# A change to a kernel

A Trainium2 kernel in Tile. Each change is traced through the code before it is run; then its result is given, and at the end why.

## The inputs

The reference program's inputs, by name, type and shape:

~~~text
x: float32 [2, 256, 256]
ctx_1024: float32 [2, 4096, 256]
mask_BxS2_bk0: bool [2, 4096]
mask_BxS2_ik0: int32 [2, 4096]
L0_xattn_Wq: float32 [256, 256]
L0_xattn_bq: float32 [256]
L0_xattn_Wk: float32 [256, 256]
L0_xattn_bk: float32 [256]
L0_xattn_Wv: float32 [256, 256]
L0_xattn_bv: float32 [256]
L0_xattn_Wo: float32 [256, 256]
L0_xattn_bo: float32 [256]
L0_attn_scale1: float32 [256]
L0_attn_scale2: float32 [256]
L0_attn_gamma: float32 [256]
L0_attn_qkv_w: float32 [768, 256]
L0_attn_proj_w: float32 [256, 256]
L0_attn_proj_b: float32 [256]
L0_attn_conv1_w: float32 [512, 256]
L0_attn_conv1_b: float32 [512]
L0_attn_conv2_w: float32 [256, 512]
L0_attn_conv2_b: float32 [256]
L0_ffn_w1_w: float32 [1024, 256]
L0_ffn_w1_s: float32 [1024]
L0_ffn_w2_w: float32 [1024, 256]
L0_ffn_w2_s: float32 [1024]
L0_ffn_h1_w: float32 [1024, 1024]
L0_ffn_h1_s: float32 [1024]
L0_ffn_h2_w: float32 [1024, 1024]
L0_ffn_h2_s: float32 [1024]
L0_ffn_w3_w: float32 [256, 1024]
L0_ffn_w3_s: float32 [256]
L1_xattn_Wq: float32 [256, 256]
L1_xattn_bq: float32 [256]
L1_xattn_Wk: float32 [256, 256]
L1_xattn_bk: float32 [256]
L1_xattn_Wv: float32 [256, 256]
L1_xattn_bv: float32 [256]
L1_attn_Wq: float32 [256, 256]
L1_attn_Wk: float32 [256, 256]
L1_attn_Wv: float32 [256, 256]
L1_attn_gamma: float32 [1]
L1_ffn_gate_w: float32 [8, 256]
L1_ffn_w_gate: float32 [8, 128, 256]
L1_ffn_w_up: float32 [8, 128, 256]
L1_ffn_w_down: float32 [8, 256, 128]
L2_xattn_Wq: float32 [256, 256]
L2_xattn_bq: float32 [256]
L2_xattn_Wk: float32 [256, 256]
L2_xattn_bk: float32 [256]
L2_xattn_Wv: float32 [256, 256]
L2_xattn_bv: float32 [256]
L2_attn_W_k: float32 [256, 256]
L2_attn_W_v: float32 [256, 256]
L2_attn_W_o: float32 [256, 256]
L2_ffn_router_w: float32 [256, 8]
L2_ffn_router_b: float32 [8]
L2_ffn_routed_w1: float32 [8, 256, 128]
L2_ffn_routed_w3: float32 [8, 256, 128]
L2_ffn_routed_w2: float32 [8, 128, 256]
L2_ffn_shared_w1: float32 [2, 256, 128]
L2_ffn_shared_w3: float32 [2, 256, 128]
L2_ffn_shared_w2: float32 [2, 128, 256]
L3_xattn_q_w: float32 [256, 256]
L3_xattn_q_b: float32 [256]
L3_xattn_k_w: float32 [256, 256]
L3_xattn_k_b: float32 [256]
L3_xattn_v_w: float32 [256, 256]
L3_xattn_v_b: float32 [256]
L3_attn_Wq: float32 [256, 256]
L3_attn_Wk: float32 [256, 256]
L3_attn_Wv: float32 [512, 256]
L3_attn_Wg: float32 [512, 256]
L3_attn_Wo: float32 [256, 512]
L3_attn_gnorm_w: float32 [128]
L3_ffn_wq: float32 [256, 256]
L3_ffn_bq: float32 [256]
L3_ffn_wk: float32 [256, 256]
L3_ffn_bk: float32 [256]
L3_ffn_wv: float32 [256, 256]
L3_ffn_bv: float32 [256]
L3_ffn_wo: float32 [256, 256]
L3_ffn_bo: float32 [256]
L3_ffn_ln1_g: float32 [256]
L3_ffn_ln1_b: float32 [256]
L3_ffn_ln2_g: float32 [256]
L3_ffn_ln2_b: float32 [256]
L3_ffn_wr: float32 [256, 8]
L3_ffn_w1: float32 [8, 256, 1024]
L3_ffn_b1: float32 [8, 1024]
L3_ffn_w2: float32 [8, 1024, 256]
L3_ffn_b2: float32 [8, 256]
~~~

## The kernel

This version passes the check below. Parts that the changes do not touch are left out, as marked.

~~~python
from contextlib import ExitStack
from functools import partial
import numpy as np
import concourse.bacc as bacc
import concourse.bass as bass
import concourse.tile as tile
from concourse import mybir
from concourse.bass_utils import run_bass_kernel_spmd
F32 = mybir.dt.float32
F32R = mybir.dt.float32r
BF16 = mybir.dt.bfloat16
U8 = mybir.dt.uint8
# ... lines 13 to 15 left out
AX = mybir.AxisListType
PSUM = bass.MemoryType.PSUM
DRAM = bass.MemoryType.DRAM
P = 128
B, S, D, L = 2, 256, 256, 4096
NTOK = B * S
NT = NTOK // P
QT = S // P
HEADS, HD = 16, 16
# ... lines 25 to 30 left out
STACK = 6 * HD
# ... lines 32 to 124 left out
    for i, parts in enumerate(SLOTS):
        at = 0
        for name, r, n, _ in parts:
# ... lines 128 to 175 left out
def _consts():
    p = np.arange(P)
    eye = np.eye(P, dtype=np.float32)
    tri = (p[:, None] <= p[None, :]).astype(np.float32)
    diag = (p[:, None] // HD == p[None, :] // HD).astype(np.float32)
    slot = np.broadcast_to(p.astype(np.float32), (P, P))
# ... lines 182 to 202 left out
    at, places = 0, {}
# ... lines 204 to 210 left out
def host_arrays(a):
    w = np.zeros((len(SLOTS), P, SLOT), np.float32)
    for i, parts in enumerate(SLOTS):
        at = 0
        for _, r, n, layout in parts:
# ... lines 216 to 221 left out
    ctx = a["ctx_1024"].reshape(B * L, D)
# ... lines 223 to 233 left out
def run(steps):
    for _ in steps:
        pass
class Pair:
# ... lines 238 to 241 left out
    def rearrange(self, *a, **k):
        return Pair(self.h.rearrange(*a, **k), self.l.rearrange(*a, **k))
    def to_broadcast(self, shape):
        return Pair(self.h.to_broadcast(shape), self.l.to_broadcast(shape))
class Weight:
    def __init__(self, k, name, cls="w"):
        self.k, self.cls = k, cls
        self.slot, self.at, self.r, self.n = PART_AT[name]
        self.got = {}
    def __call__(self, c, lo=0, hi=None):
        a, b = c * self.n + lo, c * self.n + (self.n if hi is None else hi)
        i = a // 512
        assert (b - 1) // 512 == i
        if i not in self.got:
            self.got[i] = self.k.load_weight(self.slot, self.at + i * 512, self.cls)
        return self.got[i][:, a - i * 512 : b - i * 512]
def f32(ap):
    return ap.bitcast(F32)
CLASSES = {
    "big": (4096, 12),
# ... lines 262 to 273 stand in the diff
        self.tc, self.nc, self.ins, self.out = tc, tc.nc, ins, out
        self.n = 0
        pool = lambda name, **k: ctx.enter_context(tc.tile_pool(name=name, **k))
        self.pools = {c: pool(c, bufs=n) for c, (_, n) in CLASSES.items()}
        self.fix = pool("fix", bufs=1)
        self.xp = pool("x", bufs=2)
        self.rowp = pool("row", bufs=3)
# ... lines 281 to 287 stand in the diff
        return pool.tile(shape, dt, tag=tag, name=f"{tag}_{self.n}", **k)
    def tile(self, cls, shape, dt=F32):
        assert int(np.prod(shape[1:])) * SIZE[dt] <= CLASSES[cls][0], (cls, shape)
        return self.t(self.pools[cls], shape, cls, dt)
    def small(self, shape, tag, dt=F32, **k):
        return self.t(self.sm, shape, tag, dt, **k)
# ... lines 294 to 312 stand in the diff
        return self.cols[:, at : at + n]
    def col_pair(self, name, i=0, n=1):
        at = COL_AT[name][0] + i
        return self.colp[:, at : at + n]
    def row(self, name, at=0, n=None):
        a, size = ROW_AT[name]
        n = n or size
        r = self.tile("t2", [P, n]) if n > 256 else self.t(self.rowp, [P, n], "row")
        load = self.nc.sync.dma_start(r, self.ins["rows"][0:1, a + at : a + at + n].to_broadcast([P, n]))
# ... lines 322 to 324 left out
    def const(self, name, dst=None, at=0, n=None):
# ... lines 326 to 328 left out
        load = self.nc.sync.dma_start(c, self.ins["consts"][:, a + at : a + at + n])
# ... lines 330 to 332 left out
    def after(self, inst, gate=None):
        gate = gate or self.gate
        self.tc.add_manual_dep(inst.ins, gate.ins.name, mybir.DependencyInfo(mybir.DependencyClass.Sync, mybir.DependencyReason.DATA), reason="not before its stage")
# ... lines 336 to 341 left out
    def split(self, dst, src, low=None):
        self.nc.scalar.copy(dst.h, src)
        (low or self.nc.gpsimd).tensor_tensor(dst.l, src, f32(dst.h), ALU.subtract)
    def split_v(self, dst, src):
        self.nc.vector.tensor_copy(dst.h, src)
        self.nc.gpsimd.tensor_tensor(dst.l, src, f32(dst.h), ALU.subtract)
    def split_ps(self, dst, ps, bias=None, scale=None):
        nc = self.nc
        if bias is not None:
            nc.scalar.activation(dst.h, ps, AF.Identity, bias=bias)
            nc.vector.scalar_tensor_tensor(dst.l, ps, bias, f32(dst.h), ALU.add, ALU.subtract)
        elif scale is not None:
            nc.scalar.activation(dst.h, ps, AF.Identity, scale=scale)
            nc.vector.scalar_tensor_tensor(dst.l, ps, scale, f32(dst.h), ALU.mult, ALU.subtract)
        else:
            nc.scalar.copy(dst.h, ps)
# ... lines 358 to 366 stand in the diff
    def proj_t(self, ps, w, xT, m):
        self.chain(ps, [(w(c, m * P, (m + 1) * P), x) for c, x in enumerate(xT)])
    def proj(self, ps, xT, t, w, lo=0, hi=None):
        self.chain(ps, [(x[:, t * P : (t + 1) * P], w(c, lo, hi)) for c, x in enumerate(xT)])
    def proj_both(self, xT, w):
        ps = self.psum2()
# ... lines 373 to 388 left out
        xn = self.tile("t2", [P, QT, D])
# ... lines 390 to 407 left out
                u = self.tile("t2", [P, 2, S])
# ... lines 409 to 420 left out
        ps = self.psum2()
# ... lines 422 to 429 left out
    def both(r):
        return r.unsqueeze(1).to_broadcast([P, 2, r.shape[1]])
    def new_x(self, b):
        return self.t(self.xp, [P, QT, D], f"x{b}")
    def add_row(self, x, row):
        xb = self.tile("t2", [P, QT, D])
        self.nc.gpsimd.tensor_tensor(xb, x, self.both(row), ALU.add)
        return xb
    def context_t(self, at):
        out = []
# ... lines 440 to 446 stand in the diff
        nc = self.nc
        xnT = self.normed_t(self.x[b])
        qT = self.proj_t_all(self.weight(f"{pre}.wq"), xnT, bias=f"{pre}.bq")
        qk = self.proj_t_all(self.weight(f"{pre}.wk"), qT, scale=scale)
        ps = self.psum()
        self.chain(ps[0:1, :S], [(self.col_pair(f"{pre}.bk", c), qT[c]) for c in range(2)])
        qrow = self.tile("t2", [1, S])
        nc.vector.tensor_scalar(qrow, ps[0:1, :S], scale, None, ALU.mult)
        ps = self.psum()
        for q in range(QT):
            nc.tensor.transpose(ps[:, q : q + 1], qrow[:, q * P : (q + 1) * P], self.eye[0:1, 0:1])
# ... lines 458 to 464 stand in the diff
        s = []
        for k in range(8):
            at = b * L + k * 512
            cT = self.context_t(at)
            if masked:
                gone = self.tile("t2", [P, 512], U8)
                nc.sync.dma_start(gone, self.ins["keep"][b : b + 1, k * 512 : (k + 1) * 512].to_broadcast([P, 512]))
                nc.vector.tensor_scalar(gone, gone, 0.0, None, ALU.is_equal)
# ... lines 473 to 479 stand in the diff
                    nc.scalar.activation(part, ps, AF.Identity, bias=qb[:, q : q + 1])
                    nc.vector.copy_predicated(part, gone, self.neg.to_broadcast([P, 512]))
# ... lines 482 to 509 stand in the diff
                at = (k + kk) % 4 * P
                for q in range(QT):
                    nc.tensor.transpose(ps[:, kk, q * P : (q + 1) * P], s[k // 8][q][:, k // 4 % 2, at : at + P], self.eye)
            pT = self.pair("pt").rearrange("p (k n) -> p k n", k=2)
            self.split_ps(pT, ps)
# ... lines 515 to 523 stand in the diff
            self.nc.vector.scalar_tensor_tensor(y[:, t, :], ps[:, t, :], ri[:, t : t + 1], xb[:, t, :], ALU.mult, ALU.add)
        self.x[b] = y
    def x_plain_out(self, b, pre, oT, ri):
        xb = self.add_row(self.x[b], self.row(f"{pre}.bv"))
        self.scaled_plus(b, self.proj_both(oT, self.weight(f"{pre}.wv")), ri, xb)
    def x0_bias(self):
        ps = self.psum()
        self.chain(ps[:, :D], [(self.col_pair("x0.bv", c).to_broadcast([P, P]), self.weight("x0.wo")(c)) for c in range(2)])
        bo = self.t(self.fix, [P, D], "x0_bo")
# ... lines 533 to 538 stand in the diff
    def rmsnorm_t(self, x, scale):
        nc = self.nc
        ss = self.small([P, QT], "ss")
        xr = self.tile("t2", [P, QT, D])
# ... lines 543 to 548 left out
        return self.transposed(self.tiles(xr), scale=scale)
    def a0(self, b):
# ... lines 551 to 557 left out
        ps = self.psum2()
        for m in range(2):
            self.proj_t(ps[:, m, :], wq, xrT, m)
        sq = self.tile("t2", [P, 2, S])
        nc.scalar.activation(sq, ps, AF.Square)
        qT = self.tile("t2", [P, 2, S])
        nc.scalar.activation(qT, sq, AF.Exp, scale=-0.5)
        kx = self.tile("t2", [P, QT, D])
        v = self.tile("t2", [P, QT, 2, P])
# ... lines 567 to 569 left out
            sq = self.tile("t2", [P, 256])
# ... lines 571 to 573 left out
        kv = self.tile("t2", [P, 2, 256])
# ... lines 575 to 584 left out
        o = self.tile("t2", [P, QT, D])
# ... lines 586 to 599 left out
        oT = self.transposed(self.tiles(o))
        ps = self.proj_both(oT, proj)
        y = self.tile("t2", [P, QT, D])
        u = self.tile("t2", [P, QT, D])
# ... lines 604 to 613 left out
            g = self.tile("t2", [P, S])
# ... lines 615 to 617 left out
        base = self.tile("t2", [P, QT, D])
        nc.gpsimd.tensor_tensor(base, x, y, ALU.add)
        ps = self.proj_both(hT, conv2)
        u = self.tile("t2", [P, QT, D])
# ... lines 622 to 625 left out
    def f0_in(self, b, h):
        nc = self.nc
        w1, w2 = self.weight("f0.w1"), self.weight("f0.w2")
        xnT = self.normed_t(self.x[b])
        for m in range(8):
            ps = self.psum2()
            self.proj_t(ps[:, 0, :], w1, xnT, m)
            self.proj_t(ps[:, 1, :], w2, xnT, m)
            g = self.tile("t2", [P, 2, S])
            nc.scalar.activation(g[:, 0, :], ps[:, 0, :], AF.Silu, scale=self.col("f0.w1", m))
            nc.vector.scalar_tensor_tensor(g[:, 1, :], ps[:, 1, :], self.col("f0.w2", m), g[:, 0, :], ALU.mult, ALU.mult)
            if len(h) == m:
                h.append(self.pair("big"))
            self.split_v(h[m][:, b * S : (b + 1) * S], g[:, 1, :])
    def f0_mid(self, h, name, classes):
        nc = self.nc
        out = []
        for i in range(4):
            w = self.weight(f"f0.{name}.{i}")
            pss = [self.psum() for m in range(2)]
            for c in range(8):
                for m in range(2):
                    self.mm3(pss[m], w(c, m * P, (m + 1) * P), h[c], c == 0, c == 7)
            for m in range(2):
                g = self.tile("t2", [P, NTOK])
                nc.scalar.activation(g, pss[m], AF.Gelu, scale=self.col(f"f0.{name}", 2 * i + m))
                out.append(self.pair(classes[len(out) // 4]))
                nc.vector.tensor_copy(out[-1].h, g)
                nc.vector.tensor_tensor(out[-1].l, g, f32(out[-1].h), ALU.subtract)
        return out
    def f0_out(self, b, h):
        nc = self.nc
        ps = self.proj_both([x[:, b * S : (b + 1) * S] for x in h], self.weight("f0.w3"))
        u = self.tile("t2", [P, QT, D])
        nc.vector.tensor_mul(u, ps, self.both(self.row("f0.w3")))
        y = self.new_x(b)
        nc.gpsimd.tensor_tensor(y, u, self.x[b], ALU.add)
        self.x[b] = y
    def a1(self, b):
# ... lines 665 to 667 left out
        xnT = self.transposed(self.tiles(xn))
        fT = self.proj_t_all(self.weight("a1.wq"), xnT)
        gT = self.proj_t_all(self.weight("a1.wk"), xnT)
        h = self.pair("t4").rearrange("p (t d) -> p t d", t=2)
        self.split_ps(h, self.proj_both(xnT, self.weight("a1.wv")))
        base = self.tile("t2", [P, QT, D])
        nc.gpsimd.tensor_tensor(base, self.x[b], xn, ALU.add)
        ps = self.psum2()
# ... lines 676 to 678 left out
        nc.vector.tensor_reduce(nm, ps, axis=AX.X, op=ALU.max, negate=True)
        p = self.tile("t2", [P, QT, S])
        su = self.small([P, QT], "su2")
        for t in range(QT):
            nc.scalar.activation(p[:, t, :], ps[:, t, :], AF.Exp, bias=nm[:, t : t + 1], accum_out=su[:, t : t + 1])
        ri = self.small([P, QT], "ri2")
        nc.vector.reciprocal(ri, su)
        pT = self.transposed(self.tiles(p))
        ps = self.psum2()
# ... lines 688 to 690 left out
        u = self.tile("t2", [P, QT, D])
# ... lines 692 to 695 left out
    def logits(self, xT, gate, bias=None):
        nc = self.nc
        ps = self.psum()
        self.chain(ps[:8, :S], [(self.col_pair(gate, 8 * c, 8), xT[c]) for c in range(2)])
        lgT = self.tile("t2", [8, S])
        nc.scalar.copy(lgT, ps[:8, :S])
        ps = self.psum()[:, : QT * 8].rearrange("p (t e) -> p t e", t=QT)
# ... lines 703 to 713 left out
    def first_max(self, v, tag):
        nc, n = self.nc, v.shape[1]
        mx = self.small([P, n], f"fm_{tag}")
        nc.vector.reduce_max(mx, v, axis=AX.X)
        at = self.small([P, n, 8], "fm_at")
# ... lines 719 to 721 left out
        nc.vector.reduce_max(most, at, axis=AX.X)
# ... lines 723 to 731 left out
    def f1_gates(self, b):
        nc = self.nc
        xnT = self.normed_t(self.x[b])
        top, hot = self.first_max(self.logits(xnT, "f1.gate"), "a")
        rw = self.small([P, QT], "rw")
        nc.scalar.activation(rw, top, AF.Sigmoid)
        g8 = self.small([P, QT, 8], "g8")
        nc.vector.tensor_mul(g8, hot, self.wide(rw))
        return xnT, g8
    def f1_up(self, xnT, g8):
        nc = self.nc
        wg, wu = Weight(self, "f1.wg"), Weight(self, "f1.wu")
        hs = [self.tile("big", [P, 8 * P]) for t in range(QT)]
        for q in range(2):
            for t in range(QT):
                psg, psu = self.psum(), self.psum()
                self.proj(psg, xnT, t, wg, q * 512, (q + 1) * 512)
                self.proj(psu, xnT, t, wu, q * 512, (q + 1) * 512)
                g = self.tile("t2", [P, 512])
                for j in range(4):
                    e, s = 4 * q + j, slice(j * P, (j + 1) * P)
                    ge = g8[:, t, e : e + 1]
                    nc.scalar.activation(g[:, s], psg[:, s], AF.Silu, scale=ge)
                    nc.vector.scalar_tensor_tensor(hs[t][:, e * P : (e + 1) * P], psu[:, s], ge, g[:, s], ALU.mult, ALU.mult)
        return hs
    def down(self, b, hT, weights):
        ps = self.psum2()
# ... lines 759 to 763 left out
    def f1_down(self, b, hs):
        wd = Weight(self, "f1.wd")
        self.down(b, self.transposed(hs, 8, "big"), [wd(e) for e in range(8)])
# ... lines 767 to 772 left out
    def parts_out(self, v, tag):
        parts = self.tile("t4", [P, 3, 2, S], BF16)
        self.thirds([parts[:, i, :, :] for i in range(3)], v, self.tile("t2", [P, 2, S]))
        dst = self.t(self.dram, [3, D, S], tag, BF16)
# ... lines 777 to 783 left out
    def fill(self, halves, src, order):
# ... lines 785 to 791 left out
    def mh_queries(self, w, xT, bias, tag, cls):
        nc = self.nc
        ps = self.psum2()
        q = self.tile("t2", [P, 2, S])
        for m in range(2):
            self.proj_t(ps[:, m, :], w, xT, m)
            nc.vector.tensor_scalar(q[:, m, :], ps[:, m, :], self.col(bias, m), 0.25, ALU.add, ALU.mult)
        src = self.parts_out(q, tag)
        qs = self.stack(STACK + 4, cls)
        for x in qs:
# ... lines 802 to 820 stand in the diff
                        nc.vector.reduce_max(pm[:, j, t, k : k + 1], ps, axis=AX.X)
                if w < 512:
                    nc.vector.reduce_max(pm[:, j, :, k], ps.rearrange("p (t n) -> p t n", t=QT), axis=AX.X)
            yield
        nm = self.small([P, 4 * QT], "mh_nm", bufs=2)
        nc.vector.tensor_reduce(nm, pm.rearrange("p j t k -> p (j t) k"), axis=AX.X, op=ALU.max, negate=True)
        parts = self.small([P, 3, 4 * QT], "mh_parts", BF16, bufs=2)
        tmp = self.small([P, 4 * QT], "mh_tmp", bufs=2)
        nc.vector.tensor_copy(parts[:, 0, :], nm)
        nc.vector.tensor_tensor(tmp, nm, parts[:, 0, :], ALU.subtract)
# ... lines 831 to 850 stand in the diff
                self.mark = nc.scalar.activation(p[:, 2 * hp : 2 * hp + 2, :], ps, AF.Exp, scale=scale)
            for j in range(4):
                nc.tensor.matmul(
                    acc[STRIP * j : STRIP * j + HD + 1, :S],
# ... lines 855 to 859 left out
            yield
        self.ot_turn ^= 1
# ... lines 862 to 868 stand in the diff
        ri = self.small([P, QT, 4], "mh_ri")
        nc.vector.reciprocal(ri, ps4[:, :, :, HD])
# ... lines 871 to 875 left out
    def a2_merged(self):
        nc = self.nc
        wk, wv = self.weight("a2.wkT"), self.weight("a2.wv")
        u = self.tile("t2", [P, 2, P])
        for c in range(2):
            ps = self.psum()
            self.chain(ps[:, :P], [(wk(d, c * P, (c + 1) * P), wv(d, c * P, (c + 1) * P)) for d in range(2)])
            self.after(nc.vector.scalar_tensor_tensor(u[:, c, :], ps[:, :P], 0.25, self.diag, ALU.mult, ALU.mult))
        self.bd = self.pair("t4", 256).rearrange("p (c n) -> p c n", c=2)
        self.split(self.bd, u)
    def a2(self, b):
        nc = self.nc
        wk, wo = self.weight("a2.wkT"), self.weight("a2.wo")
        rows = STACK + 6
        xnT = self.normed_t(self.x[b])
        ps = self.psum2()
        for m in range(2):
            self.proj_t(ps[:, m, :], wk, xnT, m)
        q = self.tile("t2", [P, 2, S])
        nc.vector.tensor_copy(q, ps)
        sq = self.tile("t2", [P, 2, S])
        nc.scalar.activation(sq, ps, AF.Square)
        src = self.parts_out(q, f"qd2{b}")
        ps = self.psum()
        for m in range(2):
            nc.tensor.matmul(ps[:HEADS, :S], lhsT=self.half[:, m, :], rhs=sq[:, m, :], start=m == 0, stop=m == 1)
        norm = self.tile("t2", [HEADS, 2, S])
        nc.vector.tensor_copy(norm[:, 0, :], ps[:HEADS, :S])
        parts = self.tile("t2", [HEADS, 3, S], BF16)
# ... lines 905 to 907 left out
        ks, qs = self.stack(rows, "big"), self.stack(rows, "big")
# ... lines 909 to 913 left out
        v = self.tile("t2", [P, QT, HEADS, HD + 1])
        self.after(nc.gpsimd.memset(v[:, :, :, HD], 1.0))
        ps = self.proj_both(xnT, wk)
        for t in range(QT):
            self.copy(v[:, t, :, :HD], ps[:, t, :].rearrange("p (h d) -> p h d", d=HD))
        o = self.tile("t2", [P, QT, D])
# ... lines 920 to 926 stand in the diff
        for c in range(2):
            self.mm3(ps[:, c, :], self.bd[:, c, :], oT[c])
        self.split_ps(mT, ps)
# ... lines 930 to 932 left out
    def f2_gates(self, b):
        nc = self.nc
        xnT = self.normed_t(self.x[b])
        lg = self.logits(xnT, "f2.gate", bias=self.row("f2.br"))
        v1, hot1 = self.first_max(lg, "a")
        v2, hot2 = self.first_max(self.without(lg, hot1), "b")
        d = self.small([P, QT], "gd")
        nc.vector.tensor_sub(d, v2, v1)
        nc.scalar.activation(d, d, AF.Exp)
        g1 = self.small([P, QT], "g1")
        nc.vector.tensor_scalar(g1, d, 1.0, None, ALU.add)
        nc.vector.reciprocal(g1, g1)
        g2 = self.small([P, QT], "g2")
        nc.vector.tensor_mul(g2, d, g1)
        g8 = self.small([P, QT, 8], "g8")
        nc.vector.tensor_mul(g8, hot1, self.wide(g1))
        h2 = self.small([P, QT, 8], "gh")
        nc.vector.tensor_mul(h2, hot2, self.wide(g2))
        nc.vector.tensor_add(g8, g8, h2)
        return xnT, g8
    def f2_up(self, xnT, g8):
        nc = self.nc
        w1, w3, s13 = Weight(self, "f2.w1"), Weight(self, "f2.w3"), Weight(self, "f2.s13")
        hs = [self.tile("big", [P, 8 * P]) for t in range(QT)]
        shared = self.tile("t2", [P, QT, 2 * P])
# ... lines 958 to 962 left out
                g = self.tile("t2", [P, 512])
# ... lines 964 to 970 left out
            g = self.tile("t2", [P, 256])
            nc.scalar.activation(g, ps[:, :256], AF.Silu)
            nc.vector.tensor_mul(shared[:, t, :], ps[:, 256:], g)
        return hs, shared
    def f2_down(self, b, hs, shared):
        w2, s2 = Weight(self, "f2.w2"), Weight(self, "f2.s2")
        hT = self.transposed(hs, 8, "big") + self.transposed(self.tiles(shared), 2, "big")
# ... lines 978 to 983 stand in the diff
        self.kd = [self.t(self.dram, [3, D, L], f"kd{b}", BF16) for b in range(B)]
        self.vd = [self.t(self.dram, [4, P, L // P, 4 * (HD + 1)], f"vd{b}") for b in range(B)]
        mi = self.tile("t2", [B * L // P, P], I32)
        nc.sync.dma_start(mi, self.ins["drop"].rearrange("b (k p) -> (b k) p", p=P))
        mf = self.tile("t2", [B * L // P, 4, P], BF16)
        nc.gpsimd.memset(mf, 1.0)
# ... lines 990 to 1008 stand in the diff
            part = self.tile("fill", [P, 2, 3, 256], BF16)
            tmp = self.tile("fv", [P, 2, 256])
            for m in range(2):
                bias = self.col("x3.bk", m)
                before = nc.scalar.activation(part[:, m, 0, :], ps[:, m, :], AF.Identity, bias=bias)
# ... lines 1014 to 1021 left out
            v = self.tile("fv", [P, 4, 2, 4, HD + 1])
            ones = nc.gpsimd.memset(v[:, :, :, :, HD], 1.0)
            if last is not None:
                self.after(ones, last)
            for k in range(2):
                last = nc.scalar.copy(v[:, :, k, :, :HD], ps[:, k, :].rearrange("p (g j d) -> p g j d", g=4, d=HD))
            nc.sync.dma_start(
# ... lines 1029 to 1034 stand in the diff
        ks = [[self.tile("big", [STACK + 4, 2, n], BF16) for jj in range(2)] for i in range(4)]
        for i in range(4):
            cols = slice(i * n, (i + 1) * n)
            for jj in range(2):
                h, k = 4 * g + 2 * jj, ks[i][jj]
                for r, c in enumerate(KEY_PARTS):
                    part = self.kd[b][c, h * HD : (h + 2) * HD, cols].rearrange("(h r) n -> r h n", r=HD)
                    load = nc.sync.dma_start(k[r * HD : (r + 1) * HD, :, :], part)
# ... lines 1043 to 1045 left out
                load = nc.sync.dma_start(k[STACK:, :, :], more)
# ... lines 1047 to 1049 left out
    def x3_values(self, b, g, gate):
        vs = []
        for i in range(4):
# ... lines 1053 to 1059 stand in the diff
        steps = [(b, g) for b in range(B) for g in range(4)]
        qs, o, keys, vals = {}, {}, {}, {}
        def ready(i):
            b, g = steps[i]
            if g == 0:
                xnT = self.normed_t(self.x[b])
                qs[b] = self.mh_queries(self.weight("x3.wq"), xnT, "x3.bq", f"qd3{b}", "t4")
                o[b] = self.new_x(b)
            keys[i] = self.x3_keys(b, g, self.gate if i == 0 else None)
# ... lines 1069 to 1074 stand in the diff
            shift = ready(i + 1) if i + 1 < len(steps) else iter(())
            for k, _ in enumerate(apply):
                if k % 4 == 1:
                    next(shift, None)
            run(shift)
            if g == 3:
# ... lines 1081 to 1087 stand in the diff
        gn = self.row("a3.gn")
        gw = gn.unsqueeze(1).to_broadcast([P, 4, P])
        xnT = self.normed_t(self.x[b])
        turn = self.const("turn", self.tile("t2", [P, 2 * S])).rearrange("p (i n) -> p i n", i=2)
        qT = self.tile("t2", [P, 2, S])
        kT = self.tile("t4", [P, 2, 2, S])
# ... lines 1094 to 1106 stand in the diff
                nc.gpsimd.tensor_tensor(kT[:64, 0, :, :], u[:64], w[:64], ALU.add)
                nc.vector.tensor_tensor(kT[64:, 1, :, :], u[64:], w[64:], ALU.add)
        v, gg = self.tile("fill", [P, QT, 512]), self.tile("fill", [P, QT, 512])
# ... lines 1110 to 1118 left out
        on = self.tile("fill", [P, QT, 512])
        aT = []
        for h in range(4):
# ... lines 1122 to 1126 left out
            aT.append(self.tile("t2", [P, 2, S]))
# ... lines 1128 to 1133 left out
            sq = self.tile("t2", [P, 4, P])
# ... lines 1135 to 1140 left out
            u = self.tile("t2", [P, 4, P])
# ... lines 1142 to 1147 left out
    def f3_attn(self, b):
        nc = self.nc
        rows = STACK + 3
# ... lines 1151 to 1153 left out
        qs = self.mh_queries(Weight(self, "f3.wq"), hT, "f3.bq", f"qdf{b}", "fill")
        kk = self.tile("t2", [P, 2, S])
        ps = self.psum2()
# ... lines 1157 to 1163 left out
        v = self.tile("t2", [P, QT, HEADS, HD + 1])
        self.after(nc.gpsimd.memset(v[:, :, :, HD], 1.0))
        ps = self.proj_both(hT, wv)
        for t in range(QT):
            nc.vector.tensor_add(v[:, t, :, :HD], ps[:, t, :].rearrange("p (h d) -> p h d", d=HD), bv)
        o = self.tile("t2", [P, QT, D])
        key = self.head(ks)
        for g in range(4):
            keys = lambda j, at, n, g=g: key(4 * g + j)[:, at : at + n]
# ... lines 1173 to 1179 stand in the diff
        nc.vector.tensor_add(y, self.proj_both(oT, wo), xb)
        base = self.new_x(b)
        nc.gpsimd.tensor_tensor(base, self.x[b], y, ALU.add)
        h2 = self.layernorm(y)
        nc.vector.tensor_mul(h2, h2, self.both(self.row("f3.g2")))
        nc.gpsimd.tensor_tensor(h2, h2, self.both(self.row("f3.c2")), ALU.add)
        return h2, base
# ... lines 1187 to 1192 stand in the diff
            nc.vector.tensor_copy(lg[:, 2 * b : 2 * b + 2, :], self.logits(hT, "f3.gate"))
        sm = lambda tag, n=8: self.small([P, NT, n] if n > 1 else [P, NT], tag, bufs=1)
        mx = sm("r_mx", 1)
        nc.vector.reduce_max(mx, lg, axis=AX.X)
# ... lines 1197 to 1199 left out
        su = sm("r_su", 1)
        nc.vector.reduce_sum(su, pr, axis=AX.X)
# ... lines 1202 to 1204 left out
        _, hot1 = self.first_max(pr, "a")
        _, hot2 = self.first_max(self.without(lg, hot1), "b")
        nc.vector.tensor_copy(m[:, :, :8], hot1)
        nc.vector.tensor_copy(m[:, :, 8:], hot2)
        ps = self.psum()
# ... lines 1210 to 1232 left out
        gate, gk = sm("r_gate"), sm("r_gk")
        for k, dst in ((0, gate), (1, gk)):
# ... lines 1235 to 1240 left out
        self.gate = nc.vector.tensor_scalar(place, place, -1.0, None, ALU.add)
        h2p = []
        for b in range(B):
            x = self.pair("t4").rearrange("p (t d) -> p t d", t=2)
# ... lines 1245 to 1262 stand in the diff
                ps = self.psum()
                for i in range(NT):
                    to = pm[i][:, 4 * half : 4 * half + 4, :].rearrange("p e s -> p (e s)")
                    x = h2p[i][:, c * P : (c + 1) * P]
                    nc.tensor.matmul(ps, lhsT=x.h, rhs=to, start=i == 0, stop=False)
# ... lines 1268 to 1273 stand in the diff
            at = e % 4 * cap
            hT = []
            for half in range(2):
# ... lines 1277 to 1279 left out
                h = self.tile("t2", [P, 512])
# ... lines 1281 to 1290 left out
            u = self.tile("t2", [P, D])
            nc.vector.tensor_add(u, ps[:, :D], self.row("f3.b2", D * e, D))
            nc.vector.tensor_scalar(u, u, 1.0 - 0.2, None, ALU.mult)
            if e % 2 == 0:
                yp = self.pair("fill").rearrange("p (e d) -> p e d", e=2)
# ... lines 1296 to 1301 stand in the diff
                at = (2 * b + t) * P
                self.chain(ps[:, t, :], [(gT[e][:, at : at + P], ye[e]) for e in range(8)])
            o = self.tile("t2", [P, QT, D])
            nc.vector.tensor_add(o, ps, base[b])
            nc.sync.dma_start(self.out[b * S : (b + 1) * S, :].rearrange("(t p) d -> p t d", p=P), o)
    def setup(self):
        nc = self.nc
        self.eye = self.const("eye")
# ... lines 1310 to 1330 left out
        self.tri, self.places = self.const("tri"), self.const("slot")
        self.ots = [self.t(self.fix, [P, S], f"ot{i}") for i in range(2)]
# ... lines 1333 to 1389 stand in the diff
~~~

## The check

Each version is built for the chip and then run in the instruction-level simulator with its race detector on. The run must end, and the outputs must be finite and agree with the reference within bounds. A version can fail by a data race, a semaphore race, a deadlock, NaN or inf, wrong values, a read of memory that it has not written, or a refusal by the build. The simulator fills memory that was never written with NaN and refuses most reads of bytes that still belong to an earlier tile. Tile gives a tile its slot at its first write; tiles of one tag take their slots in the order in which the code first writes them, while other ready work may be reordered; a deadlock over slots is found when the kernel is built. The race detector takes semaphore waits and drains, with what follows from them, as order. Queue order serves between TensorE's matmuls and transposes, except in the row-tile case below; on another engine it does not order a compute instruction's write after an earlier compute instruction's read, whatever the distance. It also counts as data races, when nothing orders them, two engines on one PSUM bank and 32-partition quadrant, reads included; two matmuls from different row tiles of one tiling mode into one bank and quadrant; and two Pool instructions in which different Q7 cores both read or both write the same 16 partitions, the cores being counted from each operand's start partition. A wait on an engine's compute instruction covers its earlier compute instructions. Most reads of SBUF or PSUM bytes last written under another tensor's name are refused, padding included.

## Change 1, to the kernel above

~~~diff
--- before.py
+++ after.py
@@ -262,12 +262,39 @@
     "ctx": (4096, 4),
     "t4": (4096, 5),
     "pt": (4096, 2),
-    "w": (4096, 9),
+    "w": (4096, 11),
+    "raw": (2048, 6),
     "t2": (2176, 8),
-    "raw": (2048, 3),
-    "fill": (4096, 6),
+    "fill": (4096, 4),
     "fv": (2176, 4),
 }
+def woven(*parts):
+    at = [(a + (z - a) * (i + 0.5) / n, k, name) for k, (name, n, a, z) in enumerate(parts) for i in range(n)]
+    return [name for _, _, name in sorted(at)]
+ORDER = (
+    "x0.Q0 x0.Q1".split()
+    + ["x0.S0"] * 8
+    + woven(("x0.V0", 17, 0, 1), ("x0.S1", 8, 0, 1))
+    + ["a00"]
+    + ["x0.V1"] * 17
+    + "a01 f0i0 f0i1 f0m0 f0o0 f0o1".split()
+    + "x1.Q0 x1.Q1".split()
+    + ["x1.S0"] * 8
+    + woven(("x1.V0", 17, 0, 1), ("x1.S1", 8, 0, 1))
+    + ["a10"]
+    + ["x1.V1"] * 17
+    + "a11 f1g0 f1g1 f1u0 f1u1 f1d0 f1d1".split()
+    + "x2.Q0 x2.Q1".split()
+    + ["x2.S0"] * 8
+    + woven(("x2.V0", 17, 0, 1), ("x2.S1", 8, 0, 1))
+    + ["a2m0", "a20"]
+    + ["x2.V1"] * 17
+    + "a21 f2g0 f2g1 f2u0 f2u1 f2d0 f2d1".split()
+    + "kv0 kv1 kv2 kv3 kv4 kv5 kv6 kv7".split()
+    + "x30 x30 x30 x30 x30 x31 x31 x31 a30 f30 x31 a31 f31 moe0".split()
+)
+SHARED = ("x0", "a0", "f0", "x1", "a1", "x2", "a2", "x3", "mo")
+BESIDE = ("a30", "f30")
 SIZE = {F32: 4, F32R: 4, BF16: 2, U8: 1, I32: 4}
 class Perceiver:
     def __init__(self, ctx, tc, ins, out):
@@ -281,7 +308,7 @@
         self.sm = pool("small", bufs=2)
         self.ps = {c: pool(f"ps_{c}", bufs=n, space=PSUM) for c, n in (("mm", 3), ("tp", 3), ("acc", 1), ("fill", 1))}
         self.dram = pool("dram", bufs=1, space=DRAM)
-        self.flip, self.gate = 0, None
+        self.flip, self.flop, self.gate, self.moving, self.shared, self.bank = 0, 0, None, False, 0, "mm"
         self.wts = {}
     def t(self, pool, shape, tag, dt=F32, **k):
         self.n += 1
@@ -294,19 +321,22 @@
     def pair(self, cls, n=512):
         t = self.tile(cls, [P, 2, n], F32R)
         return Pair(t[:, 0, :], t[:, 1, :])
-    def psum(self, cls="mm"):
+    def psum(self, cls=None):
+        cls = cls or self.bank
         return self.t(self.ps[cls], [P, 512], cls)
-    def psum2(self, cls="mm"):
+    def psum2(self, cls=None):
         return self.psum(cls).rearrange("p (t d) -> p t d", t=2)
     def weight(self, name):
-        if name not in self.wts:
-            self.wts[name] = Weight(self, name)
-        return self.wts[name]
+        key = name, self.shared
+        if key not in self.wts:
+            self.wts[key] = Weight(self, name)
+        return self.wts[key]
     def load_weight(self, slot, at, cls):
         raw = self.tile("raw", [P, 512])
         self.nc.sync.dma_start(raw, self.ins["w"][slot, :, at : at + 512])
         w = self.pair(cls)
-        self.split(w, raw)
+        self.flop ^= 1
+        self.split(w, raw, self.nc.vector if self.moving and self.flop else None)
         return w
     def col(self, name, i=0, n=1):
         at = COL_AT[name][0] + i
@@ -358,9 +388,9 @@
             nc.vector.tensor_tensor(dst.l, ps, f32(dst.h), ALU.subtract)
     def mm3(self, ps, a, b, start=True, stop=True, shared=False):
         mm = partial(self.nc.tensor.matmul, skip_group_check=shared)
-        mm(ps, lhsT=a.h, rhs=b.h, start=start, stop=False)
+        mm(ps, lhsT=a.l, rhs=b.h, start=start, stop=False)
         mm(ps, lhsT=a.h, rhs=b.l, start=False, stop=False)
-        mm(ps, lhsT=a.l, rhs=b.h, start=False, stop=stop)
+        mm(ps, lhsT=a.h, rhs=b.h, start=False, stop=stop)
     def chain(self, ps, terms):
         for i, (a, b) in enumerate(terms):
             self.mm3(ps, a, b, i == 0, i == len(terms) - 1)
@@ -440,7 +470,7 @@
         for c in range(2):
             raw = self.tile("raw", [P, 512])
             self.nc.sync.dma_start(raw, self.ins["ctxT"][c * P : (c + 1) * P, at : at + 512])
-            out.append(self.pair("ctx"))
+            out.append(self.pair("w"))
             self.split(out[c], raw)
         return out
     def x_queries(self, b, pre, scale):
@@ -458,7 +488,7 @@
         qb = self.small([P, QT], "qb")
         nc.vector.tensor_copy(qb, ps[:, :QT])
         return qk, qb
-    def x_scores(self, b, queries, masked=False):
+    def x_scores(self, b, queries, masked, done):
         nc = self.nc
         qk, qb = queries
         mx = self.small([P, QT, 8], "mx")
@@ -473,7 +503,7 @@
             if k % 2 == 0:
                 s.append([self.tile("big", [P, 2, 512]) for q in range(QT)])
             for q in range(QT):
-                ps = self.psum()
+                ps = self.psum("tp")
                 self.chain(ps, [(qk[c][:, q * P : (q + 1) * P], cT[c]) for c in range(2)])
                 part = s[k // 2][q][:, k % 2, :]
                 if masked:
@@ -482,28 +512,28 @@
                     nc.vector.reduce_max(mx[:, q, k : k + 1], part, axis=AX.X)
                 else:
                     nc.vector.tensor_scalar(part, ps, qb[:, q : q + 1], LEAST, ALU.add, ALU.max, accum_out=mx[:, q, k : k + 1])
-        return s, mx
-    def x_exp(self, scores):
+            if k < 7:
+                yield
+        done((s, mx))
+        yield
+    def x_values(self, b, scores, done):
         nc = self.nc
         s, mx = scores
         nm = self.small([P, QT], "nm")
         nc.vector.tensor_reduce(nm, mx, axis=AX.X, op=ALU.max, negate=True)
         su = self.small([P, QT, 4], "su")
-        for k in range(4):
+        def exp(k):
             for q in range(QT):
                 nc.scalar.activation(s[k][q], s[k][q], AF.Exp, bias=nm[:, q : q + 1], accum_out=su[:, q, k : k + 1])
-        ri = self.small([P, QT], "ri")
-        nc.vector.reduce_sum(ri, su, axis=AX.X)
-        nc.vector.reciprocal(ri, ri)
-        return s, ri
-    def x_values(self, b, s):
-        nc = self.nc
+        exp(0)
         acc = self.psum2("acc")
         for k in range(0, L // P, 2):
+            if k % 8 == 2 and k < 24:
+                exp(k // 8 + 1)
             at = b * L + k * P
             raw = self.tile("raw", [P, 2, D])
             nc.sync.dma_start(raw, self.ins["ctx"][at : at + 2 * P, :].rearrange("(k p) d -> p k d", p=P))
-            cx = self.pair("ctx").rearrange("p (k d) -> p k d", k=2)
+            cx = self.pair("w").rearrange("p (k d) -> p k d", k=2)
             self.split_v(cx, raw)
             ps = self.psum2("tp")
             for kk in range(2):
@@ -515,9 +545,14 @@
             for kk in range(2):
                 for c in range(2):
                     self.mm3(acc[:, c, :], cx[:, kk, c * P : (c + 1) * P], pT[:, kk, :], k + kk + c == 0, k + kk == L // P - 1, shared=True)
+            yield
+        ri = self.small([P, QT], "ri")
+        nc.vector.reduce_sum(ri, su, axis=AX.X)
+        nc.vector.reciprocal(ri, ri)
         oT = self.pair("t4").rearrange("p (c n) -> p c n", c=2)
         self.split_ps(oT, acc)
-        return [oT[:, 0, :], oT[:, 1, :]]
+        done([oT[:, 0, :], oT[:, 1, :]], ri)
+        yield
     def scaled_plus(self, b, ps, ri, xb):
         y = self.new_x(b)
         for t in range(QT):
@@ -533,6 +568,8 @@
         self.nc.vector.tensor_add(bo, ps[:, :D], self.row("x0.bo"))
         self.bo = bo
     def x0_out(self, b, oT, ri):
+        if b == 0:
+            self.x0_bias()
         xb = self.add_row(self.x[b], self.bo)
         cT = self.proj_t_all(self.weight("x0.wv"), oT)
         self.scaled_plus(b, self.proj_both(cT, self.weight("x0.wo")), ri, xb)
@@ -802,19 +839,17 @@
             nc.gpsimd.memset(x[STACK : STACK + 3, :, :], 0.0)
         self.fill(qs, src, QUERY_PARTS)
         return qs
-    def mh_shift(self, qs, g, keys, rows, nk, tags=("tp",)):
+    def mh_shift(self, qs, g, keys, rows, nk, bank="tp"):
         nc = self.nc
         w = min(nk, 512)
         pm = self.small([P, 4, QT, nk // w], f"pm{nk}", bufs=2)
         query = self.head(qs)
-        turn = 0
         for k in range(nk // w):
             for j in range(4):
                 ps = None
                 for t in range(QT):
                     if ps is None or w == 512:
-                        ps = self.psum(tags[turn % len(tags)])
-                        turn += 1
+                        ps = self.psum(bank)
                     out = ps if w == 512 else ps[:, t * w : (t + 1) * w]
                     nc.tensor.matmul(out, lhsT=query(4 * g + j)[:rows, t * P : (t + 1) * P], rhs=keys(j, k * w, w), start=True, stop=True)
                     if w == 512:
@@ -831,20 +866,20 @@
         nc.vector.tensor_copy(parts[:, 1, :], tmp)
         nc.vector.tensor_tensor(parts[:, 2, :], tmp, parts[:, 1, :], ALU.subtract)
         for jj in range(2):
-            ps = self.psum("tp")
+            ps = self.psum(bank)
             for i in range(4):
                 nc.tensor.matmul(ps[STACK : STACK + 3, i * P : (i + 1) * P], lhsT=parts[:, :, 4 * jj + i], rhs=self.eyeb, start=True, stop=True)
             h = 4 * g + 2 * jj
             self.copy(qs[h // 8][STACK : STACK + 3, h % 8 : h % 8 + 2, :], ps[STACK : STACK + 3, :].rearrange("p (j n) -> p j n", j=2))
-    def mh_apply(self, qs, g, keys, rows, nk, v, o, cls, scale=1.0, acc="acc"):
-        nc = self.nc
-        acc = self.psum(acc)
+    def mh_apply(self, qs, g, keys, rows, nk, v, o, cls, scale=1.0, banks=("mm", "tp", "acc")):
+        nc = self.nc
+        acc = self.psum(banks[2])
         n = nk // P
         query = self.head(qs)
         for k in range(n):
             p = self.tile(cls, [P, 4, S])
             for hp in range(2):
-                ps = self.psum2()
+                ps = self.psum2(banks[0])
                 for jj in range(2):
                     j = 2 * hp + jj
                     nc.tensor.matmul(ps[:, jj, :], lhsT=keys(j, k * P, P), rhs=query(4 * g + j)[:rows, :], start=True, stop=True)
@@ -862,7 +897,7 @@
         oT = self.ots[self.ot_turn]
         for j in range(4):
             self.copy(oT[STRIP * j : STRIP * j + HD + 1, :], acc[STRIP * j : STRIP * j + HD + 1, :S])
-        ps = self.psum("tp")
+        ps = self.psum(banks[1])
         for t in range(QT):
             nc.tensor.transpose(ps[:, t * P : (t + 1) * P], oT[:, t * P : (t + 1) * P], self.eye)
         ps4 = ps[:, :S].rearrange("p (t j r) -> p t j r", t=QT, j=4)
@@ -920,7 +955,7 @@
         key = self.head(ks)
         for g in range(4):
             keys = lambda j, at, n: key(4 * g + j)[:, at : at + n]
-            run(self.mh_apply(qs, g, keys, rows, S, lambda k, j: v[:, k, 4 * g + j, :], o, "ctx", scale=0.5))
+            run(self.mh_apply(qs, g, keys, rows, S, lambda k, j: v[:, k, 4 * g + j, :], o, "ctx", scale=0.5, banks=("mm", "mm", "mm")))
         oT = self.transposed(self.tiles(o))
         mT = self.pair("t4").rearrange("p (c n) -> p c n", c=2)
         ps = self.psum2()
@@ -978,6 +1013,7 @@
         self.down(b, hT, [w2(e) for e in range(8)] + [s2(e) for e in range(2)])
     def kv_setup(self):
         nc = self.nc
+        self.kv_last = None, None
         self.kv_w = [Weight(self, f"x3.{n}", "fill") for n in ("wk", "wv")]
         for w in self.kv_w:
             w(0)
@@ -990,19 +1026,18 @@
         nc.vector.tensor_scalar(mf[:, 3, :], mi, 0.0, -BIG, ALU.is_gt, ALU.mult)
         self.md = self.t(self.dram, [4, B, L], "md", BF16)
         nc.sync.dma_start(self.md.rearrange("r b (k p) -> (b k) r p", p=P), mf)
-    def kv(self):
+    def kv(self, chunks):
         nc = self.nc
         wk, wv = self.kv_w
-        before = last = None
-        for n in range(B * L // 256):
+        before, last = self.kv_last
+        for n in chunks:
             b, at = n // (L // 256), n % (L // 256) * 256
+            cT = self.pair("fill").rearrange("p (c n) -> p c n", c=2)
             raw = self.tile("fv", [P, 2, 256])
             load = nc.sync.dma_start(raw, self.ins["ctxT"][:, n * 256 : (n + 1) * 256].rearrange("(c p) n -> p c n", p=P))
             if before is not None:
                 self.after(load, before)
-            cT = self.pair("fill").rearrange("p (c n) -> p c n", c=2)
-            nc.vector.tensor_copy(cT.h, raw)
-            nc.gpsimd.tensor_tensor(cT.l, raw, f32(cT.h), ALU.subtract)
+            self.split_v(cT, raw)
             ps = self.psum2("fill")
             for m in range(2):
                 self.chain(ps[:, m, :], [(wk(c, m * P, (m + 1) * P), cT[:, c, :]) for c in range(2)])
@@ -1029,6 +1064,7 @@
                 self.vd[b][:, :, at // P : at // P + 2, :].rearrange("g p k e -> p g k e"),
                 v.rearrange("p g k j d -> p g k (j d)"),
             )
+        self.kv_last = before, last
     def x3_keys(self, b, g, gate=None):
         nc = self.nc
         n = L // 4
@@ -1053,7 +1089,7 @@
             vs.append(self.tile("fv", [P, 8, 4, HD + 1]))
             self.after(self.nc.sync.dma_start(vs[i].rearrange("p k j d -> p k (j d)"), self.vd[b][g, :, 8 * i : 8 * i + 8, :]), gate)
         return lambda k, j: vs[k // 8][:, k % 8, j, :]
-    def x3(self, then):
+    def x3(self):
         nc = self.nc
         rows = STACK + 4
         bv = self.row("x3.bv")
@@ -1069,6 +1105,7 @@
             vals[i] = self.x3_values(b, g, self.gate if i == 0 else self.mark)
             return self.mh_shift(qs[b], g, keys[i], rows, L)
         run(ready(0))
+        yield
         for i, (b, g) in enumerate(steps):
             apply = self.mh_apply(qs[b], g, keys.pop(i), rows, L, vals.pop(i), o[b], "ctx")
             next(apply)
@@ -1081,7 +1118,7 @@
                 nc.gpsimd.tensor_tensor(o[b], o[b], self.both(bv), ALU.add)
                 nc.vector.tensor_add(o[b], o[b], self.x[b])
                 self.x[b] = o[b]
-                then(b)
+            yield
     def a3(self, b):
         nc = self.nc
         ws = {f"a3.{n}": Weight(self, f"a3.{n}") for n in ("wq", "wqs", "wk", "wks", "wv", "wg", "wo")}
@@ -1094,13 +1131,12 @@
         self.after(nc.gpsimd.memset(kT[64:, 0, :, :], 0.0))
         self.after(nc.gpsimd.memset(kT[:64, 1, :, :], 0.0))
         for i, n in enumerate("qk"):
-            ps = [self.psum2(), self.psum2()]
-            for j, w in enumerate((f"a3.w{n}", f"a3.w{n}s")):
+            u, w = self.tile("t2", [P, 2, S]), self.tile("t2", [P, 2, S])
+            for j, (name, dst) in enumerate(((f"a3.w{n}", u), (f"a3.w{n}s", w))):
+                ps = self.psum2()
                 for m in range(2):
-                    self.proj_t(ps[j][:, m, :], ws[w], xnT, m)
-            u, w = self.tile("t2", [P, 2, S]), self.tile("t2", [P, 2, S])
-            nc.vector.tensor_mul(u, ps[0], self.both(turn[:, 0, :]))
-            nc.vector.tensor_mul(w, ps[1], self.both(turn[:, 1, :]))
+                    self.proj_t(ps[:, m, :], ws[name], xnT, m)
+                nc.vector.tensor_mul(dst, ps, self.both(turn[:, j, :]))
             if i == 0:
                 nc.gpsimd.tensor_tensor(qT, u, w, ALU.add)
             else:
@@ -1173,7 +1209,7 @@
             run(self.mh_shift(qs, g, keys, rows, S))
         for g in range(4):
             keys = lambda j, at, n, g=g: key(4 * g + j)[:, at : at + n]
-            run(self.mh_apply(qs, g, keys, rows, S, lambda k, j: v[:, k, 4 * g + j, :], o, "ctx", acc="fill"))
+            run(self.mh_apply(qs, g, keys, rows, S, lambda k, j: v[:, k, 4 * g + j, :], o, "ctx", banks=("tp", "tp", "fill") if b == 0 else ("mm", "mm", "fill")))
         xb = self.add_row(xn, self.row("f3.bo"))
         oT = self.transposed(self.tiles(o))
         y = self.tile("t2", [P, QT, D])
@@ -1187,6 +1223,7 @@
     def moe(self, h2s, base):
         nc = self.nc
         cap = P
+        self.moving = True
         lg = self.small([P, NT, 8], "r_lg", bufs=1)
         for b in range(B):
             hT = self.transposed(self.tiles(h2s[b]))
@@ -1245,18 +1282,9 @@
             self.split(x, h2s[b])
             h2p += [x[:, 0, :], x[:, 1, :]]
         pm = []
-        gT = [self.pair("big") for e in range(8)]
         for i in range(NT):
             pm.append(self.tile("ctx", [P, 8, cap], F32R))
-            gm = self.tile("t4", [P, 8, cap])
             nc.vector.tensor_tensor(pm[i], self.places.unsqueeze(1).to_broadcast([P, 8, cap]), place[:, i, :].unsqueeze(2).to_broadcast([P, 8, cap]), ALU.is_equal)
-            nc.gpsimd.tensor_tensor(gm, f32(pm[i]), gate[:, i, :].unsqueeze(2).to_broadcast([P, 8, cap]), ALU.mult)
-            for h in range(2):
-                ps = self.psum().rearrange("p (e t) -> p e t", e=4)
-                for e in range(4):
-                    nc.tensor.transpose(ps[:, e, :], gm[:, 4 * h + e, :], self.eye)
-                for e in range(4):
-                    self.split_ps(gT[4 * h + e][:, i * P : (i + 1) * P], ps[:, e, :])
         buf = {}
         for half in range(2):
             for c in range(2):
@@ -1268,6 +1296,16 @@
                     nc.tensor.matmul(ps, lhsT=x.l, rhs=to, start=False, stop=i == NT - 1)
                 buf[c, half] = self.pair("big")
                 self.split_ps(buf[c, half], ps)
+        gT = [self.pair("big") for e in range(8)]
+        def gates(i, h):
+            gm = self.tile("t4", [P, 4, cap])
+            weights = gate[:, i, 4 * h : 4 * h + 4].unsqueeze(2).to_broadcast([P, 4, cap])
+            nc.gpsimd.tensor_tensor(gm, f32(pm[i][:, 4 * h : 4 * h + 4, :]), weights, ALU.mult)
+            ps = self.psum().rearrange("p (e t) -> p e t", e=4)
+            for e in range(4):
+                nc.tensor.transpose(ps[:, e, :], gm[:, e, :], self.eye)
+            for e in range(4):
+                self.split_ps(gT[4 * h + e][:, i * P : (i + 1) * P], ps[:, e, :])
         ye = []
         for e in range(8):
             w1, w2 = self.weight(f"f3.w1.{e}"), self.weight(f"f3.w2.{e}")
@@ -1296,6 +1334,7 @@
             ye.append(yp[:, e % 2, :])
             self.split(ye[e], u)
             self.gate = added
+            gates(e // 2, e % 2)
         for b in range(B):
             ps = self.psum2()
             for t in range(QT):
@@ -1333,57 +1372,84 @@
         self.ot_turn = 0
         for x in self.ots:
             nc.gpsimd.memset(x, 0.0)
-    def x_layer(self, pre, scale, masked, out, then, between=None):
-        q = [self.x_queries(b, pre, scale) for b in range(B)]
-        s = [self.x_scores(b, q[b], masked) for b in range(B)]
-        p = []
-        for b in range(B):
-            e, ri = self.x_exp(s[b])
-            oT = self.x_values(b, e)
-            out(b, oT, ri)
-            if b == 0:
-                then(0)
+    def stages(self):
+        q, e = {}, {}
+        def queries(pre, scale):
+            def go(b):
+                q[b] = self.x_queries(b, pre, scale)
+            return go
+        running = {}
+        def steps(key, make):
+            if key not in running:
+                running[key] = make()
+            next(running[key])
+        def scores(pre):
+            def go(b):
+                steps((pre, "S", b), lambda: self.x_scores(b, q[b], pre == "x0", lambda r: e.update({b: r})))
+            return go
+        def values(pre):
+            def put(b, oT, ri):
+                if pre == "x0":
+                    self.x0_out(b, oT, ri)
+                else:
+                    self.x_plain_out(b, pre, oT, ri)
+            def go(b):
+                steps((pre, "V", b), lambda: self.x_values(b, e[b], lambda *r: put(b, *r)))
+            return go
+        f, h, x3 = {}, [], self.x3()
+        def mids(b):
+            h[:] = self.f0_mid(h, "h1", ("big", "ctx"))
+            h[:] = self.f0_mid(h, "h2", ("big", "big"))
+        def gates(fn):
+            def go(b):
+                f[b] = fn(b)
+            return go
+        def up(fn):
+            def go(b):
+                f[b] = fn(*f[b])
+            return go
+        def attn(b):
+            f[b] = self.f3_attn(b)
+        s = {
+            "a0": self.a0,
+            "f0i": lambda b: self.f0_in(b, h),
+            "f0m": mids,
+            "f0o": lambda b: self.f0_out(b, h),
+            "a1": self.a1,
+            "f1g": gates(self.f1_gates),
+            "f1u": up(self.f1_up),
+            "f1d": lambda b: self.f1_down(b, f[b]),
+            "a2m": lambda b: self.a2_merged(),
+            "a2": self.a2,
+            "f2g": gates(self.f2_gates),
+            "f2u": up(self.f2_up),
+            "f2d": lambda b: self.f2_down(b, *f[b]),
+            "kv": lambda n: self.kv(range(4 * n, 4 * n + 4)),
+            "x3": lambda b: next(x3, None),
+            "a3": self.a3,
+            "f3": attn,
+            "moe": lambda b: self.moe([f[b][0] for b in range(B)], [f[b][1] for b in range(B)]),
+        }
+        for pre, scale in (("x0", 1.0 / 16.0), ("x1", 1.0), ("x2", 4.0)):
+            s[f"{pre}.Q"] = queries(pre, scale)
+            s[f"{pre}.S"] = scores(pre)
+            s[f"{pre}.V"] = values(pre)
+        return s
     def run(self):
         self.setup()
         self.kv_setup()
-        self.x_layer("x0", 1.0 / 16.0, True, self.x0_out_first, self.a0)
-        self.a0(1)
-        h = []
-        for b in range(B):
-            self.f0_in(b, h)
-        h = self.f0_mid(h, "h1", ("big", "ctx"))
-        h = self.f0_mid(h, "h2", ("big", "big"))
-        for b in range(B):
-            self.f0_out(b, h)
-        self.x_layer("x1", 1.0, False, lambda b, o, r: self.x_plain_out(b, "x1", o, r), self.a1)
-        self.a1(1)
-        g = [self.f1_gates(b) for b in range(B)]
-        hs = [self.f1_up(*g[b]) for b in range(B)]
-        for b in range(B):
-            self.f1_down(b, hs[b])
-        self.x_layer("x2", 4.0, False, lambda b, o, r: self.x_plain_out(b, "x2", o, r), lambda b: (self.a2_merged(), self.a2(b)))
-        self.a2(1)
-        g = [self.f2_gates(b) for b in range(B)]
-        hs = [self.f2_up(*g[b]) for b in range(B)]
-        for b in range(B):
-            self.f2_down(b, *hs[b])
-        self.kv()
-        f = []
-        def then(b):
-            self.a3(b)
-            f.append(self.f3_attn(b))
-        self.x3(then)
-        self.moe([x for x, _ in f], [x for _, x in f])
-    def x0_out_first(self, b, oT, ri):
-        if b == 0:
-            self.x0_bias()
-        self.x0_out(b, oT, ri)
+        stages = self.stages()
+        for step in ORDER:
+            name, n = step[:-1], int(step[-1])
+            self.shared = n if name[-1] != "v" and name[:2] not in SHARED else 0
+            self.bank = "fill" if step in BESIDE else "mm"
+            stages[name](n)
 def kernel(**inputs):
     arrays = host_arrays({k: np.asarray(v) for k, v in inputs.items()})
     nc = bacc.Bacc("TRN2", target_bir_lowering=False, num_devices=1)
     ins = {n: nc.dram_tensor(f"in_{n}", a.shape, mybir.dt.from_np(a.dtype), kind="ExternalInput").ap() for n, a in arrays.items()}
     out = nc.dram_tensor("out", (NTOK, D), F32, kind="ExternalOutput").ap()
-    with tile.TileContext(nc, schedule_with_timeline_sim=True) as tc, ExitStack() as ctx:
+    with tile.TileContext(nc, schedule_with_timeline_sim=True, auto_bufs=True) as tc, ExitStack() as ctx:
         Perceiver(ctx, tc, ins, out).run()
     r = run_bass_kernel_spmd(nc, [{f"in_{n}": a for n, a in arrays.items()}], core_ids=[0])
     return r.results[0]["out"].reshape(B, S, D)
~~~

### Trace

1. The hunks in order.
   - CLASSES: `w` 9→11, `raw` 3→6, `fill` 6→4. `ORDER`, `woven`, `SHARED` and `BESIDE` are new.
   - `psum` takes a default bank from `self.bank`. Weights are cached under name and `self.shared`. `load_weight` alternates the low half between Pool and Vector once `self.moving` is set.
   - `mm3` reverses its three products. Context pairs move from `ctx` to `w`.
   - `x_scores` becomes a generator using bank `tp`. `x_values` absorbs the exponentials.
   - `x0_out` calls `x0_bias`. `mh_shift` and `mh_apply` take bank names. `a2` and `f3_attn` name banks.
   - `kv` runs in chunks, `x3` yields, and `a3` holds one PSUM tile per product.
   - `moe` defers the `gT` transposes. `stages`/`run` replace the straight calls. `auto_bufs=True` is added.

2. Do the generators meet their number of calls? `x_scores` yields after k=0..6, then once after `done((s, mx))`: 8, and ORDER has 8. `x_values` yields for k=0,2,...,30 (16), then once more: 17, and ORDER has 17. `x3` yields after `ready(0)` and after each of eight steps: 9. ORDER gives five `x30` and four `x31`. Batch 0 ends at step 3, the fifth call, before `a30`. Step 7 ends before `a31`. The counts agree.

3. Are scores exponentiated before their transposes? `exp(0)` precedes k=0. `exp(k // 8 + 1)` fires at k=2, 10, 18, giving groups 1, 2, 3. Group 1 is first transposed at k=8, group 3 at k=24. All four columns of `su` are written before `reduce_sum`. This closes.

4. Does weaving exhaust `big`? S0 writes 8 of 12. S1 takes two at each even k, so its third pair (k=4, place 4.5/8=0.56) needs group 0 freed. V0 finishes group 0 at 3.5/17=0.21. Its fourth pair at 0.81 needs group 1, done at 7.5/17=0.44. Code order alone is enough, and `tp` tiles are consumed as they come.

5. Does `mm3` break accumulation? The first product now carries `start=start`, the last `stop=stop`. In the shared accumulator only k+kk+c=0 starts. The Trainium skill's PSUM page says that a starting matmul clears the whole bank's bits on the quadrants written, so c=1 overwrites first and then adds. The next start comes in a new `acc` tile. The reordered sum is the same three terms.

6. PSUM residency. In `a2`, `banks=("mm", "mm", "mm")` holds one accumulator and leaves two of three banks for the products. For `f30` the accumulator is the single `fill` bank, and its products use `tp`. The later `proj_both` takes `fill` after the accumulator is copied out. In `a30`, `ps = self.psum2()` is now consumed by `tensor_mul(dst, ps, ...)` before the next one. The value and attention products of `a3` are left out, so their residency is not decided.

7. `fill` with four slots: `kv` holds `wk` and `wv`, then `cT` and `part`, four in all, and each trip frees two. `a3` holds `v`, `gg` and `on`: three. `moe` creates a `yp` at e=0,2,4,6, four held until the output. Each fits. Chunks n=0..7 cover 0..31, and `self.kv_last` carries `before` and `last`.

8. `moe`: `buf` takes four `big` and `gT` eight, exactly 12. `gates(e // 2, e % 2)` visits i=0..3 with both halves, so all columns of all eight `gT` are written before the final chain. `gm` is [P,4,128], 2048 bytes. The added Vector subtraction reads two SBUF operands from partition 0 and writes `F32R` SBUF, legal there.

9. Does `w` deadlock now that `cx` shares its tag? During x0.V1, `x0.wv` and `x0.wo` are held, as are the a0 weights awaiting `a01`. Eleven slots leave room for eight a0 tiles and one `cx`. The a0 weight list is left out, so no finding rests on it.

10. Space. Classes: 4096 × (12+4+5+2+11+4) = 155648. `raw` 12288, `t2` 17408, `fv` 8704. Sum 194048. `x`: two tags, two slots, 2048 each = 8192. `row`: 3 × 1024 = 3072. Total 205312. The skill's SBUF page gives 224 KiB less 16 KiB of descriptor scratch, about 208 KiB, leaving about 7,600.

11. Fixed tiles, taking the constants as resident: `eye`, `tri`, `places` and `diag` at 512 each = 2048; `bo` 1024; two `ots` of 1024 = 2048; `eyeb` 256; `half` 128. These make 5504, leaving about 2,100. The two column tables also sit there; the f0 scales alone are 32 columns and the gate pairs 48 pairs, over 500 bytes, leaving under 1676.

12. `small`, two slots per tag: `pm4096` 256, `fm_at` up to 128, `mx` 64, `g8` 64, `gh` 64, `mh_parts` 48, then `pm256`, `mh_nm`, `mh_tmp`, `mh_ri` and `su` at 32 each: 784. A dozen more tags (`qb`, `nm`, `ri`, `ss`, `su2`, `ri2`, `fm_a`, `fm_b`, `rw`, `gd`, `g1`, `g2`) take 8 to 32 bytes according to padding. With 32-byte padding all these, in two slots, are about 2360 bytes. The single-slot `r_` tags add five of 128 or less among the printed ones, and more are left out. The sum passes the remaining 1676.

13. Does the old version contradict this? It had 9 `w`, 3 `raw`, 6 `fill`: 6144 bytes less, so the same sum stays some 3 to 5 KiB below the limit. The count is thus compatible with the passing kernel and crosses 208 KiB only through this change.

14. Weighing: ordering, indices and accumulation close. The a0 weight residency and the single-bank a3 stage are possible deadlocks in unprinted code. The SBUF total is the first obstacle, a matter of one or two KiB over. What `auto_bufs=True` does to the counts is not shown, and it could make the pools fit. The forecast is a refusal for space, held with moderate confidence.

Verdict before the run: the build refuses it (chance of passing: 46 in 100).

### Result

The version passed the check.

## Why change 1 passed

A near version was refused by the build:

~~~text
ValueError: only gpsimd can initiate dmas that cast (dtypes that differ, or float32r to float32r), but attempted to cast in_=AP(tensor=DRamTensorHandle(name='in_w', shape=VecI64([46, 128, 2048]), dtype=dt.float32r, base_partition=0, manual_sbuf_range=None, manual_base_name=None, donated_from=None), offset=6554112, ap=[[2048, 128], [1, 512]], const_val=None, runtime_checks=(), dep_tracking_offset=None) to out=AP(tensor=Tile(name='fill_17_138', shape=VecI64([128, 2, 512]), dtype=dt.float32r, base_partition=0, manual_sbuf_range=None, manual_base_name=None, donated_from=None), offset=512, ap=[[1024, 128], [1, 512]], const_val=None, runtime_checks=(), dep_tracking_offset=None)
[cut]
~~~

From that version to this one (the hunks that bear on the fault; 2 others are left out):

~~~diff
--- before.py
+++ after.py
@@ -332,8 +333,9 @@
         return self.wts[key]
     def load_weight(self, slot, at, cls):
+        raw = self.tile("raw", [P, 512])
+        self.nc.sync.dma_start(raw, self.ins["w"][slot, :, at : at + 512])
         w = self.pair(cls)
-        self.nc.sync.dma_start(w.l, self.ins["w"][slot, :, at : at + 512].bitcast(F32R))
         self.flop ^= 1
-        self.split(w, f32(w.l), self.nc.vector if self.moving and self.flop else None)
+        self.split(w, raw, self.nc.vector if self.moving and self.flop else None)
         return w
     def col(self, name, i=0, n=1):
@@ -467,7 +469,8 @@
         out = []
         for c in range(2):
+            raw = self.tile("raw", [P, 512])
+            self.nc.sync.dma_start(raw, self.ins["ctxT"][c * P : (c + 1) * P, at : at + 512])
             out.append(self.pair("w"))
-            self.nc.sync.dma_start(out[c].l, self.ins["ctxT"][c * P : (c + 1) * P, at : at + 512].bitcast(F32R))
-            self.split(out[c], f32(out[c].l))
+            self.split(out[c], raw)
         return out
     def x_queries(self, b, pre, scale):
@@ -529,7 +532,8 @@
                 exp(k // 8 + 1)
             at = b * L + k * P
+            raw = self.tile("raw", [P, 2, D])
+            nc.sync.dma_start(raw, self.ins["ctx"][at : at + 2 * P, :].rearrange("(k p) d -> p k d", p=P))
             cx = self.pair("w").rearrange("p (k d) -> p k d", k=2)
-            nc.sync.dma_start(cx.l, self.ins["ctx"][at : at + 2 * P, :].bitcast(F32R).rearrange("(k p) d -> p k d", p=P))
-            self.split_v(cx, f32(cx.l))
+            self.split_v(cx, raw)
             ps = self.psum2("tp")
             for kk in range(2):
@@ -1030,8 +1034,9 @@
             b, at = n // (L // 256), n % (L // 256) * 256
             cT = self.pair("fill").rearrange("p (c n) -> p c n", c=2)
-            load = nc.sync.dma_start(cT.l, self.ins["ctxT"][:, n * 256 : (n + 1) * 256].bitcast(F32R).rearrange("(c p) n -> p c n", p=P))
+            raw = self.tile("fv", [P, 2, 256])
+            load = nc.sync.dma_start(raw, self.ins["ctxT"][:, n * 256 : (n + 1) * 256].rearrange("(c p) n -> p c n", p=P))
             if before is not None:
                 self.after(load, before)
-            self.split_v(cT, f32(cT.l))
+            self.split_v(cT, raw)
             ps = self.psum2("fill")
             for m in range(2):
~~~

The easiest place to break is the staging of loads. `load_weight` keeps `raw = self.tile("raw", [P, 512])`, an F32 tile. `sync.dma_start` fills it with F32 data, and only then does an engine write the F32R pair, in `self.split(w, raw, ...)`. The context loads use `raw` in the same way, and `kv` uses an `fv` tile.

The near version loaded straight into the pair through `w.l` and `.bitcast(F32R)`. Its message names `in_w` as source and `fill_17_138`, `[128, 2, 512]`, as destination, so the load met first is a weight of class `fill`, as in `kv_setup`. The three context loads had the same form; no run reached them. The rule stands in the message and in the Trainium skill's DMA page: a float32r destination always counts as a cast, and only Pool may start a casting DMA.

The rest holds by counts. The generators take 8, 17 and 9 calls. The woven scores first take the four free `big` slots; from k=4 they need slots that the values have by then freed. `gT` and `buf` fill exactly twelve. The printed query and key loop of `a3` now consumes each `psum2()` before the next, which matters when `self.bank` is the single `fill` bank. That the memory fits is shown by the pass; how `auto_bufs=True` contributes is not shown.

On a chip. No chip run of this version is shown, and a pass in the simulator leaves that open.

The trace in hindsight. Steps 12 and 14 went wrong. "The sum passes the remaining 1676" became a refusal, although the total took constants as resident and pool counts as literal. Step 14 itself says that what `auto_bufs=True` does is not shown. The large sum, 205312 bytes, recounts correctly, and so does the growth of 6144. The two-slot `small` tags that step 12 lists come to 2368 with 32-byte padding against "about 2360", which changes little. Step 13's "crosses 208 KiB only through this change" rests on the same total and falls with it. The pass shows that an assumed resident, the literal slot counts or the limit used does not hold; it does not say which. A total resting on both could not rank above the checks that had closed.

No step visited the dtype of the DMA destinations. Step 8 looked only at the added Vector subtraction. The printed `raw = self.tile("raw", [P, 512])` takes the default `dt=F32`, while `pair` makes F32R. Those lines would have shown why `raw` exists and that the changed loads stay legal. Steps 2 to 5 hold on recount.

To carry over. When staging buffers for F32R operands are resized or moved, check that each sync-queue load still lands in an F32 tile and that an engine writes the F32R one. Do not forecast a space refusal from a margin of one or two KiB when the same change turns on an option such as `auto_bufs=True` whose effect is unknown.
